# A change to a kernel

A Trainium2 kernel in raw Bass. Each change is traced through the code before it is run; then its result is given, and at the end why.

## The inputs

From the reference program:

~~~python
kernel_name = 'mk_conv_attn_hybrid_d2_conv_nchw128_r2_8d187c'
~~~

The reference program's inputs, by name, type and shape:

~~~text
x: float32 [4, 64, 32, 32]
L0_conv_gamma: float32 [64]
L0_conv_beta: float32 [64]
L0_conv_W_in: float32 [256, 64]
L0_conv_conv_w: float32 [128, 1, 4]
L0_conv_conv_b: float32 [128]
L0_conv_W_x: float32 [36, 128]
L0_conv_W_dt: float32 [128, 4]
L0_conv_b_dt: float32 [128]
L0_conv_A_log: float32 [128, 16]
L0_conv_D_skip: float32 [128]
L0_conv_W_out: float32 [64, 128]
L0_conv_W_p: float32 [64, 64]
L0_conv_b_p: float32 [64]
L0_conv_s1: float32 [1]
L0_conv_s2: float32 [1]
L1_attn_Wq: float32 [64, 64]
L1_attn_Wk: float32 [64, 64]
L1_attn_Wv: float32 [64, 64]
L1_ffn_ffn_w1: float32 [33, 19, 64, 256]
L1_ffn_ffn_b1: float32 [33, 19, 256]
L1_ffn_ffn_w2: float32 [33, 19, 256, 64]
L1_ffn_ffn_b2: float32 [33, 19, 64]
L1_ffn_wq: float32 [33, 19, 64, 64]
L1_ffn_wk: float32 [33, 19, 64, 64]
L1_ffn_wv: float32 [33, 19, 64, 64]
L1_ffn_wo: float32 [33, 19, 64, 64]
L1_ffn_attn_mask: bool [33, 19]
L1_ffn_ffn_mask: bool [33, 19]
~~~

## The kernel

This version passes the check below. Parts that the changes do not touch are left out, as marked.

~~~python
import concourse.bass as bass
from concourse import mybir
from contextlib import ExitStack
FP32 = mybir.dt.float32
BF16 = mybir.dt.bfloat16
I32 = mybir.dt.int32
U32 = mybir.dt.uint32
U8 = mybir.dt.uint8
ALU = mybir.AluOpType
ACT = mybir.ActivationFunctionType
AX = mybir.AxisListType
B, C, L = 4, 64, 1024
DI, NS, DR = 128, 16, 4
NSEQ = 2 * B
NSTEP, NOPS, HID = 33, 19, 256
XW = L + 4
HALF = 512
# ... lines 18 to 20 left out
SCALE = float(C) ** -0.5
IDN, PAIR, CEN, MEAN, CAUS, SELV, IOTA, PERM = 0, 128, 256, 384, 512, 640, 672, 744
CONSTW = PERM + C
MASKW = -(-NSTEP * NOPS // 4)
def atleast(eng, sem, value):
    if not isinstance(value, int) or value > 0:
        eng.wait_ge(sem, value)
# ... lines 28 to 30 left out
class Attention:
    GRP = T2C // 128
    def __init__(self, nc, ctx, w, causal, bufs=None):
        tag = "l1_" if causal else "ex_"
        def sb(name, shape):
            return ctx.enter_context(nc.sbuf_tensor(tag + name, shape, FP32))
        def ps(name, shape):
            return ctx.enter_context(nc.psum_tensor(tag + name, shape, FP32))
        def sem(name):
            return ctx.enter_context(nc.semaphore(tag + name))
# ... lines 41 to 54 left out
        self.turned, self.pts_dve, self.pts_act = sem("turned"), sem("pts_dve"), sem("pts_act")
# ... lines 56 to 58 left out
        for sem, count in counts:
            eng.sem_inc(sem, count)
    def prime_pe(self, pe):
        for sem, count in ((self.q_full, 4), (self.k_full, 4), (self.v_full, 4), (self.s_full, 2 * self.GRP),
                           (self.turned, 4 * self.GRP), (self.o_full, self.GRP)):
            pe.sem_inc(sem, count)
    def prime_act(self, act):
        for sem, count in ((self.q_out, 4), (self.v_act, 2), (self.p_done, 2 * self.GRP), (self.pts_act, 2 * self.GRP), (self.rb_out, self.GRP)):
            act.sem_inc(sem, count)
    def prime_dve(self, dve):
        for sem, count in ((self.k_out, 4), (self.v_dve, 2), (self.nm_done, 2 * self.GRP), (self.pts_dve, 2 * self.GRP),
                           (self.rc_done, self.GRP), (self.o_out, self.GRP)):
# ... lines 71 to 88 left out
        return sum(len(self.halves(v)) for v in range(g)) if self.causal else 2 * g
# ... lines 90 to 103 left out
    def pe_project_v(self, pe, k, src, wv, quads):
        nc = self.nc
        for m in quads:
            atleast(pe, (self.v_dve, self.v_act)[m % 2], 2 * k + m // 2)
            for j in range(4):
                g = 4 * m + j
                last = nc.tensor.matmul((self.ob, self.rb)[m % 2][:, j * 128:(j + 1) * 128],
                                        src[:, g * 128:(g + 1) * 128], wv[:, :], start=True, stop=True)
            last.then_inc(self.v_full, 1)
    def act_project(self, act, k, chunks):
        for c in chunks:
            act.wait_ge(self.q_full, 4 * k + c + 1)
            self.nc.scalar.activation(self.qt[:, c * HALF:(c + 1) * HALF], self.pt[:, 0:HALF], ACT.Copy,
                                      scale=SCALE).then_inc(self.q_out, 1)
# ... lines 118 to 132 left out
    def pe_scores(self, pe, k, g):
# ... lines 134 to 138 left out
        for a in range(0, plain, HALF):
            m = min(HALF, plain - a)
            for r in range(2):
                rows = slice(C * r, C * r + C)
                last = nc.tensor.matmul(self.s[r][:, o + a:o + a + m], self.qt[rows, g * 128:(g + 1) * 128],
# ... lines 144 to 146 left out
        if self.causal:
            for r in range(2):
                rows = slice(C * r, C * r + C)
# ... lines 150 to 154 left out
    def pe_turn(self, pe, k, g, r):
        nc = self.nc
        pe.wait_ge(self.p_done, 2 * (self.GRP * k + g) + r + 1)
        if g == 0 and r == 0 and not self.causal:
            pe.wait_ge(self.q_out, 4 * k + 4)
            pe.wait_ge(self.k_out, 4 * k + 4)
        for h, (a, m) in enumerate(self.halves(g)):
            if r == 0 and not (self.small(g) and self.small(g - 1)):
                atleast(pe, self.pts_act, self.evacs_done(k, g))
            if r == 0 and self.small(g - 1):
                atleast(pe, self.pts_dve, self.evacs_done(k, g))
            if r == 1 and self.small(g):
                atleast(pe, self.pts_act, self.evacs_done(k, g))
            if r == 1 and not self.small(g):
                pe.wait_ge(self.pts_dve, self.evacs_done(k, g) + len(self.halves(g)))
            o = self.turn_start(g, r)
            for j in range(a, a + m, 128):
                last = nc.tensor.transpose(self.pt[:, o + j:o + j + 128], self.p[g % 2][r][:, j:j + 128],
                                           self.w["cst"][:, IDN:IDN + 128])
            last.then_inc(self.turned, 1)
    def pe_values(self, pe, k, g, early=None):
        nc, p, bank = self.nc, g // 8, (self.ob, self.rb)[g % 2]
# ... lines 177 to 191 left out
        for j in range(n):
            for r in range(2):
                last = nc.tensor.matmul(bank[C * r:C * r + C, 0:128], self.vv[:, p * 8 + j, r, :],
# ... lines 195 to 225 left out
    def dve_turned(self, dve, k, g):
        for h, (a, m) in enumerate(self.halves(g)):
            dve.wait_ge(self.turned, self.turns_done(k, g, 0) + h + 1)
            atleast(dve, self.o_full, self.GRP * k + g - 1)
            self.nc.vector.tensor_copy(self.pts[g % 2][0][:, a:a + m], self.pt[:, a:a + m]).then_inc(self.pts_dve, 1)
# ... lines 231 to 270 left out
        bank = (self.ob, self.rb)[g % 2]
# ... lines 272 to 297 left out
def build_all(nc, w, inp, scr, out):
    ctx = ExitStack()
    with ctx:
        def sb(name, shape, dt=FP32):
            return ctx.enter_context(nc.sbuf_tensor(name, shape, dt))
        def ps(name, shape):
# ... lines 304 to 313 stand in the diff
        gate = [gate_all[:, i * L:(i + 1) * L] for i in range(2)]
        dt_all = sb("dt_all", [DI, 2 * L])
        dt = [dt_all[:, i * L:(i + 1) * L] for i in range(2)]
        dtu_all = sb("dtu_all", [DI, 2 * L])
        dtu = [dtu_all[:, i * L:(i + 1) * L] for i in range(2)]
        yg = [sb(f"yg_{i}", [DI, L]) for i in range(2)]
        bcs = [sb(f"bcs_{i}", [128, HALF]) for i in range(2)]
# ... lines 321 to 331 stand in the diff
        b_full, dbu_done, da_done, scan_done = sem("b_full"), sem("dbu_done"), sem("da_done"), sem("scan_done")
        pooled_done, hc_done, hc_used = sem("pooled_done"), sem("hc_done"), sem("hc_used")
        y_free, xm_done = sem("y_free"), sem("xm_done")
        px_full = [sem(f"px_full{h}") for h in range(2)]
        px_free = [sem(f"px_free{h}") for h in range(2)]
        u_done, bc_done = sem("u_done"), sem("bc_done")
# ... lines 338 to 343 stand in the diff
        ident, xs = w["cst"][:, IDN:IDN + 128], w["xs"]
        def half(h):
# ... lines 346 to 357 stand in the diff
        def full(s, piece):
            if s == 0:
                return {X: 1, DT: 2, ADD: 3}[piece]
            return 3 + 5 * (s - 1) + outs_before(s - 1) + piece
        def bc_at(s, h):
            return px[h][:, :] if s else pb[1][:, h * HALF:(h + 1) * HALF]
# ... lines 364 to 367 left out
        def freed(s):
            return 1 + 2 * (s - 1) + outs_before(s - 1) if s else 0
        def freed_out(b):
            return freed(2 * b + 3) + 2 if b < B - 1 else freed(NSEQ)
        cst = w["cst"]
        nat = gate[1][:, :].rearrange("p (s c) -> p s c", c=128)
        NCA, NCB, NBC, NO, NP_, NQ, NK, NV = range(8)
# ... lines 375 to 383 left out
        stats, mv = sb("stats", [128, 2, 2, 6]), sb("mv", [128, 2, 2])
        gm, gdev, grs = sb("gm", [128, 2]), sb("gdev", [128, 2]), sb("grs", [128, 2])
        z0, zn = [dbu[p] for p in range(2)], [hh[p] for p in range(2)]
        sq, sd = [dt[1], u2[1]], [dtu[1], yg[1]]
        aff = [[hc[0], hc[1]], [dt[1], dtu[1]]]
# ... lines 389 to 399 stand in the diff
            sem("gsd_done"), sem("grs_done"), sem("z0_done"), sem("dev_done"), sem("sq_done"), sem("var_done"))
        sd_done, rs_done, zn_done, lo_set, hi_set, aff_done = (
            sem("sd_done"), sem("rs_done"), sem("zn_done"), sem("lo_set"), sem("hi_set"), sem("aff_done"))
        xs_in = [sem(f"xs_in{s}") for s in range(NSEQ)]
# ... lines 404 to 414 left out
        at = Attention(nc, ctx, w, True, bufs)
# ... lines 416 to 450 left out
        wa = [store[:, 128 * i:128 * i + 128] for i in range(4)]
        w1, w2 = store[:, 512:512 + HID], store[:, 768:896].rearrange("p (m c) -> p m c", m=2)
        b1, b2 = store[:, 896:898], store[:, 898:899]
        row, top, idx = store[0:1, 900:932], store[0:1, 932:940], store[0:1, 940:948].bitcast(U32)
        nxt, nxt_i, word = store[0:1, 948:949], store[0:1, 949:950].bitcast(I32), store[0:1, 952:956].bitcast(I32)
        zh = [[[t[:, m * HALF:(m + 1) * HALF] for m in range(2)] for t in pair] for pair in ((hc[1], hc[2]), (cc[2], cc[3]))]
        token = da[2][:, 0:130]
# ... lines 458 to 461 left out
        zeroed, att_loaded, hid_loaded, ffn_loaded = sem("ex_zeroed"), sem("att_loaded"), sem("hid_loaded"), sem("ffn_loaded")
        row_full, pick, word_done, word_read = sem("row_full"), sem("pick"), sem("word_done"), sem("word_read")
        wo_full, h_att, z1_full, zh_act, zh_dve, z2_full, h_ffn = (
# ... lines 465 to 471 stand in the diff
        def run(eng, attend, feed, select=None):
            word_regs = [eng.alloc_register(f"word{i}") for i in range(4)]
# ... lines 474 to 508 left out
        def pe_x(pe, s, h):
            atleast(pe, px_free[h], freed(s))
            if s == 0:
# ... lines 512 to 519 stand in the diff
        def pe_bc(pe, s, h):
            pe.wait_ge(u_done, 2 * s + h + 1)
            if s:
                pe.wait_ge(g_done, 2 * (s - 1) + h + 1)
            else:
                pe.wait_ge(turn_out, len(turns))
            nc.tensor.matmul(bc_at(s, h), w["wbc"][:, :], u2[s % 2][:, half(h)], start=True, stop=True,
                             skip_group_check=True).then_inc(px_full[h] if s else bc0_full[h], 1)
        def pe_dt(pe, s, h):
# ... lines 529 to 534 stand in the diff
            pe.wait_ge(ln_done, 2 * s + h + 1)
            nc.tensor.matmul(px[h][:, :], ident, ex[:, half(h)], start=False, stop=False, skip_group_check=True)
            nc.tensor.matmul(px[h][:, :], ident, rl[:, half(h)], start=False, stop=True,
                             skip_group_check=True).then_inc(px_full[h], 1)
        def pe_gate(pe, q, h):
            if q < LAST:
# ... lines 541 to 553 stand in the diff
                pe.wait_ge(bc_done, 2 * q + 2)
            atleast(pe, scan_done, u - 1)
            for h in range(2):
                last = nc.tensor.matmul(pb[u % 2][:, half(h)], cst[part(h), SELV + n:SELV + n + 1].broadcast_to((C, 128)),
                                        bcs[q % 2][part(h), :], start=True, stop=True)
            last.then_inc(b_full, 1)
        def pe_sum(pe, u):
# ... lines 561 to 567 stand in the diff
                for t in range(2):
                    last = nc.tensor.matmul(py[part(t), half(r)], ident[part(r), part(r)], hc[u % NHC][part(r), half(t)],
                                            start=(n == 0), stop=(n == NS - 1), skip_group_check=True)
                last.then_inc(hc_used, 1)
        def pe_skip(pe, q):
            for r in range(2):
                for t in range(2):
                    nc.tensor.matmul(py[part(t), half(r)], w["dskd"][part(r), part(r)], u2[q % 2][part(r), half(t)],
                                     start=False, stop=False, skip_group_check=True)
# ... lines 577 to 582 stand in the diff
                for h in range(2):
                    at, rows = (s * B + b) * XW + 3 + h * HALF + h, slice(C * h, C * h + C)
                    to = part(b % 2)
                    nc.tensor.matmul(px[h][to, :], w["skip"][rows, s, to], xs[rows, at:at + HALF], start=(s == 0), stop=False, skip_group_check=True)
        def pe_out_late(pe, b):
            to = part(b % 2)
            for r in range(2):
                pe.wait_ge(y_free, 2 * (2 * b + 1) + r + 1)
                for s in range(2):
                    for t in range(2):
                        last = nc.tensor.matmul(px[t][to, :], w["wo"][part(t), part(r)], yg[s][part(t), half(r)],
                                                start=False, stop=(r == 1 and s == 1), skip_group_check=True)
                        if r == 1 and s == 1:
                            last.then_inc(px_full[t], 1)
# ... lines 597 to 603 left out
        WDT = len(early)
# ... lines 605 to 609 left out
        def pe_turn(pe, n):
            if n == 0:
                pe.wait_ge(scaled, 4)
            if n == 2:
                pe.wait_ge(vec_in, 16 * 6)
            if n == 3:
                pe.wait_ge(act_w_in, 16 * 8)
            if n == WDT + 1:
                pe.wait_ge(mixed_done, 7)
            atleast(pe, turn_out, n - 1)
            if n == WDT:
                pe.wait_ge(turn_out, 4)
                nc.tensor.matmul(turn_at(n), nat_x, wdtT, start=True, stop=True).then_inc(turned, 1)
                return
            src, rows, to, _ = turns[n]
            if n == len(turns) - 1:
                pe.wait_ge(s_spread, 2)
            nc.tensor.transpose(turn_at(n, to.shape), src, cst[0:rows, IDN:IDN + rows]).then_inc(turned, 1)
# ... lines 628 to 630 left out
        def pe_dev(pe, p, h):
            pe.wait_ge(z0_done, 2 * p + h + 1)
            nc.tensor.matmul(dev_at[p][h], cst[:, CEN:CEN + 128], z0[p][:, half(h)], start=True, stop=True).then_inc(dev_done, 1)
# ... lines 634 to 675 left out
        def pe_v(pe, m):
            pe.wait_ge(zq_done, 2 * (m // 2) + 2)
            for j in range(4):
                g = 4 * m + j
                last = nc.tensor.matmul(v_at[m][:, j * 128:(j + 1) * 128], zq[:, g * 128:(g + 1) * 128], w["wv1"][:, :],
# ... lines 681 to 745 left out
        def pe_hidden(pe, k, ka, c):
            pe.wait_ge(h_ffn, NCH * (k - 1) + NCH)
            pe.wait_ge(h_att, NCH * (ka - 1) + c + 1)
            for m, used in ((0, zh_act), (1, zh_dve)):
                for r in range(2):
                    pe.wait_ge(used, 2 * (NCH * k + c) + r - 1)
                    rows = slice(C * r, C * r + C)
# ... lines 753 to 756 left out
        def pe_feed(pe, k, ka, e, n, b):
            pe.wait_ge(hid_loaded, HID_LOADS * k + HID_LOADS)
            pe_hidden(pe, k, ka, 0)
            for c in range(NCH):
# ... lines 761 to 770 left out
                for m, made in ((0, zh_act), (1, zh_dve)):
                    pe.wait_ge(made, 2 * (NCH * k + c) + 2)
                    for r in range(2):
                        last = nc.tensor.matmul(py[C * r:C * r + C, col(c % 2)], w2[:, m, :], zh[c % 2][r][m],
                                                start=(m == 0), stop=(m == 1), skip_group_check=True)
                last.then_inc(z2_full, 1)
# ... lines 777 to 780 left out
        def _(pe):
            ea.prime_pe(pe)
# ... lines 783 to 795 stand in the diff
                pe_turn(pe, n)
            for h in range(2):
                pe_x(pe, 0, h)
            for n in range(WDT + 5, len(turns)):
                pe_turn(pe, n)
# ... lines 801 to 803 left out
                pe_bc(pe, 0, h)
            pe_late(pe)
# ... lines 806 to 811 stand in the diff
            pe.wait_ge(sd_done, 4)
            pe_b(pe, 0)
            for u in range(UNITS):
# ... lines 815 to 842 stand in the diff
            pe_sum(pe, UNITS - 2)
            pe_scores(pe, 0)
            pe_sum(pe, UNITS - 1)
            pe_out_late(pe, B - 1)
            at.pe_turn(pe, 0, 0, 0)
# ... lines 848 to 947 left out
        def act_gate(act, q, h):
            act.wait_ge(px_full[h], full_gate(q))
            atleast(act, y_free, 2 * (q - 2) + h + 1)
            nc.scalar.activation(gate[q % 2][:, half(h)], px[h][:, :], ACT.Silu).then_inc(g_done, 1)
        def act_exp(act, u):
# ... lines 953 to 957 left out
            if pooled(u):
                if u == 1:
                    act.wait_ge(bc_done, 2)
# ... lines 961 to 972 stand in the diff
            nc.scalar.activation(w["xm2"][r:r + C, at:at + HALF], px[h][r:r + C, :], ACT.Copy).then_inc(xm_done, 1)
            act.wait_ge(xm_done, 2 * b + h + 1)
            act.sem_inc(px_free[h], 1)
# ... lines 976 to 981 left out
        def act_mid_exp(act, call, c):
            act.wait_ge(ln_sd, nth(call, c) + 1)
            nc.scalar.activation(sd_at(c), sd_at(c), ACT.Exp, scale=-0.5).then_inc(ln_rs, 1)
# ... lines 985 to 1056 left out
        def _(act):
# ... lines 1058 to 1106 left out
            for piece in (act_dt, act_one, act_bc, act_ln):
                for h in range(2):
# ... lines 1109 to 1114 stand in the diff
            for h in range(2):
                act_dt_out(act, 0, h)
            act.wait_ge(small_done, 1)
# ... lines 1118 to 1144 stand in the diff
                act_q(act, c)
            for r in range(2):
                at.act_exp(act, 0, 0, r)
            for h in range(2):
                act_out(act, B - 1, h)
# ... lines 1150 to 1206 left out
        def dve_dtu(dve, s, h):
            dve.wait_ge(dt_done, 2 * s + h + 1)
            if s >= 2:
                dve.wait_ge(pooled_done, NP * (s - 1))
            if s == 1:
                for v in (5, 7):
                    dve.wait_ge(xs_in[v], 32)
            nc.vector.tensor_tensor(dtu[s % 2][:, half(h)], px[h][:, :], u2[s % 2][:, half(h)], ALU.mult).then_inc(dtu_done, 1)
            dve.wait_ge(dtu_done, 2 * s + h + 1)
            dve.sem_inc(px_free[h], 1)
        def dve_unit(dve, u):
            q, n = divmod(u, NS)
            if n == 0:
                dve.wait_ge(dtu_done, 2 * q + 2)
            if pooled(u):
# ... lines 1222 to 1234 stand in the diff
            for h in range(2):
                dve.wait_ge(hc_used, 2 * NS * (q + 1) - 1 + h)
# ... lines 1237 to 1239 left out
                nc.vector.tensor_tensor(yg[q % 2][:, half(h)], py[:, half(h)], gate[q % 2][:, half(h)], ALU.mult).then_inc(y_free, 1)
        def dve_turned(dve, n):
            to, by = (w["wdt"][:, :], 1.0) if n == WDT else turns[n][2:]
            dve.wait_ge(turned, n + 1)
            nc.vector.tensor_scalar(to, turn_at(n, to.shape), by, None, ALU.mult).then_inc(turn_out, 1)
# ... lines 1245 to 1250 left out
        def dve_group(dve, p):
            here = slice(p, p + 1)
            dve.wait_ge(pair_done, p + 1)
            nc.vector.tensor_tensor(gdev[:, here], mv[:, p, 0:1], pg[p][:, 0:1], ALU.subtract).then_inc(gn_chain, 1)
            nc.vector.tensor_copy(gm[:, here], pg[p][:, 0:1]).then_inc(gn_chain, 1)
            dve.wait_ge(gn_chain, 3 * p + 1)
            nc.vector.scalar_tensor_tensor(gdev[:, here], gdev[:, here], gdev[:, here], pg[p][:, 1:2], ALU.mult, ALU.add).then_inc(gn_chain, 1)
        def dve_normed(dve, p, h):
            dve.wait_ge(grs_done, p + 1)
            dve.wait_ge(gn_chain, 3 * p + 3)
            at = p * L + h * HALF
            nc.vector.tensor_scalar(z0[p][:, half(h)], w["xst"][:, at:at + HALF], gm[:, p:p + 1], grs[:, p:p + 1],
                                    ALU.subtract, ALU.mult).then_inc(z0_done, 1)
# ... lines 1264 to 1302 left out
        def finish(dve, g):
            here, temp = slice(g * 128, g * 128 + 128), o[:, (g % 8) * 128:(g % 8) * 128 + 128]
# ... lines 1305 to 1311 stand in the diff
                dve.wait_ge(row_full, 1)
                nc.vector.tensor_copy(row[:, 0:NOPS], px[0][0:1, 256:256 + NOPS]).then_inc(pick, 1)
            at.output(dve, 0, g, temp)
            dve.wait_ge(at.o_out, g + 1)
            nc.vector.tensor_tensor(t2[:, here], temp, t1[:, here], ALU.add).then_inc(t2_done, 1)
        def dve_h(dve, c):
            dve.wait_ge(ln_rs, LN3 + c + 1)
            nc.vector.tensor_tensor(hn[:, col(c)], last_dev[c], last_sd(c), ALU.mult).then_inc(h_att, 1)
# ... lines 1320 to 1383 left out
        @block.vector
        def _(dve):
# ... lines 1386 to 1403 stand in the diff
                dve_zn(dve, 0, h)
                dve_lowered(dve, h)
            for n in range(WDT + 1, WDT + 5):
                dve_turned(dve, n)
            for n in range(WDT + 5, len(turns)):
# ... lines 1409 to 1413 left out
            nc.vector.tensor_tensor(w["bp"][:, :], w["vcol"][:, 0, 5:6], pb[0][:, 128:129], ALU.add).then_inc(wp_out, 1)
            dve.wait_ge(a_exp, 1)
            nc.vector.tensor_scalar(w["aneg"][:, :], w["aneg"][:, :], -1.0, None, ALU.mult).then_inc(small_done, 1)
# ... lines 1417 to 1422 left out
            for u in range(UNITS):
                q, n = divmod(u, NS)
                if n == LAG and q > 0:
                    dve_y(dve, q - 1)
# ... lines 1427 to 1435 stand in the diff
            for c in range(2):
                dve_k(dve, c)
# ... lines 1438 to 1477 left out
                dve_h(dve, c)
            finish(dve, GRP - 1)
# ... lines 1480 to 1493 stand in the diff
            k, q = pool_count(u), u // NS
            pool.wait_ge(bb_in[k % 2], 16 * (k // 2 + 1))
            pool.wait_ge(dtu_done, 2 * q + 2)
            if k >= NDB:
                v = next(v for v in range(u - 1, -1, -1) if pooled(v) and pool_count(v) == k - NDB)
                pool.wait_ge(scan_done, v + 1)
            nc.gpsimd.tensor_tensor(dbu[k % NDB][:, :], bb[k % 2][:, :], dtu[q % 2][:, :], ALU.mult).then_inc(pooled_done, 1)
# ... lines 1501 to 1515 left out
        def pool_codes(pool):
# ... lines 1517 to 1524 left out
            nc.gpsimd.tensor_scalar(flags[:, 1, :], flags[:, 1, :], 2.0, None, ALU.mult).then_inc(code_chain, 1)
# ... lines 1526 to 1528 left out
            nc.gpsimd.tensor_scalar(flags[:, 1, :], flags[:, 0, :], 0.0, 1000.0, ALU.is_equal, ALU.mult).then_inc(code_chain, 1)
# ... lines 1530 to 1532 left out
            nc.gpsimd.tensor_tensor(w["code"][:, 0:n].rearrange("a (b o) -> a b o", o=NOPS),
                                    flags[:, 0, :].rearrange("a (b o) -> a b o", o=NOPS),
                                    cst[0:1, IOTA:IOTA + NSTEP].unsqueeze(2).broadcast_to((1, NSTEP, NOPS)), ALU.add).then_inc(code_chain, 1)
        @block.gpsimd
# ... lines 1537 to 1544 stand in the diff
                s = slice(C * r, C * r + C)
                for slot, name in ((NP_, "W_p"), (NQ, "Wq"), (NK, "Wk"), (NV, "Wv")):
                    pool.dma_start(nat[s, slot, s], inp[name]).then_inc(late_in, 16)
            nc.gpsimd.memset(svec, 1.0).then_inc(s_spread, 1)
            nc.gpsimd.memset(xs[:, :].rearrange("p (s t) -> p s t", t=XW)[:, :, 0:4], 0.0).then_inc(pad_set, 1)
# ... lines 1550 to 1552 left out
            for slot, lo, hi in ((0, 3, 2), (1, 1, 0)):
                for part, tap in ((0, lo), (1, hi)):
                    nc.gpsimd.tensor_scalar(nat2[:, slot, C * part:C * part + C].rearrange("p (y x) -> p y x", y=8), shuffled(win[:, 0, :]),
                                            conv_w[:, tap:tap + 1], None, ALU.mult).then_inc(mixed_done, 1)
# ... lines 1557 to 1573 left out
            pool.wait_ge(turn_out, len(turns))
            for k in range(2):
                rows = slice(C * k, C * k + C)
                for i, at in ((0, IDN + C * k), (1, PERM)):
                    for r in range(2):
                        nc.gpsimd.tensor_scalar(w["skip"][rows, i, C * r:C * r + C], cst[rows, at:at + C],
                                                w["scol"][rows, i:i + 1], None, ALU.mult).then_inc(skip_set, 1)
                pool.wait_ge(skip_set, 4 * k + 4)
            nc.gpsimd.tensor_scalar(w["dskd"][:, :], cst[:, IDN:IDN + 128], w["dsk"][:, :], None, ALU.mult).then_inc(sel_done, 1)
            affine(1, 0)
# ... lines 1584 to 1596 stand in the diff
                pool_sum(pool, c)
                if c < NCH - 1:
# ... lines 1599 to 1622 left out
        def sp_scratch(sp, s):
            sp.wait_ge(bc_done, 2 * s + 2)
            if s >= 2:
                for i in range(NCC):
                    sp.wait_ge(c_in[i], 16 * len([u for u in range(NS * (s - 1)) if u % NCC == i]))
                for i in range(2 if NP else 0):
                    sp.wait_ge(bb_in[i], 16 * ((NP * (s - 1) + 1 - i) // 2))
            for h in range(2):
                sp.dma_start(scr[s % 2, :, half(h)], bcs[s % 2][C * h:C * h + 32, :]).then_inc(scr_in, 16)
        def sp_c(sp, u):
# ... lines 1633 to 1639 stand in the diff
                return
            k, (q, n) = pool_count(u), divmod(u, NS)
            if n < 3:
                sp.wait_ge(scr_in, 32 * (q + 1))
            atleast(sp, pooled_done, k - 1)
            sp.dma_start(bb[k % 2][:, :], scr[q % 2, n:n + 1, :].broadcast_to((128, L))).then_inc(bb_in[k % 2], 16)
        @block.sync
        def _(sp):
            xd = inp["x"].rearrange("(p r) c h w -> p (r c) (h w)", r=2)
            for p in range(2):
                sp.dma_start(w["xst"][:, p * L:(p + 1) * L], xd[p, :, :]).then_inc(x_in[p], 16)
# ... lines 1651 to 1659 left out
            def spread(s):
                b, kind = s // 2, s % 2
                p, rows = b // 2, slice(C * (b % 2), C * (b % 2) + C)
# ... lines 1663 to 1705 left out
        at = 0
# ... lines 1707 to 1727 left out
    same = (r[:, None] // C == r[None, :] // C)
# ... lines 1729 to 1753 left out
~~~

## The check

Each version is built for the chip and then run in the instruction-level simulator with its race detector on. The run must end, and the outputs must be finite and agree with the reference within bounds. A version can fail by a data race, a semaphore race, a deadlock, NaN or inf, wrong values, a read of memory that it has not written, or a refusal by the build. The simulator fills memory that was never written with NaN and refuses most reads of bytes that still belong to an earlier tile.

## Change 1, to the kernel above

~~~diff
--- before.py
+++ after.py
@@ -304,10 +304,10 @@
             return ctx.enter_context(nc.psum_tensor(name, shape, FP32))
         def sem(name):
             return ctx.enter_context(nc.semaphore(name))
-        POOLED = (1, 4, 6, 8, 10, 12, 14)
-        NP = len(POOLED)
-        NHH, NHC, NCC, NDA, NDB, LAG = 4, 3, 4, 3, 2, 3
-        LAST, UNITS, SKIP_AT, AHEAD = NSEQ - 1, NS * NSEQ, 8, 1
+        POOLED, CROSSED = ((1, 3, 6, 8, 11, 13), (1, 3, 5, 8, 10, 13)), ((5, 10, 15), (6, 11, 15))
+        NP = len(POOLED[0])
+        NHH, NHC, NCC, NDA, NDB, LAG = 4, 4, 4, 3, 2, 4
+        LAST, UNITS, SKIP_AT = NSEQ - 1, NS * NSEQ, 8
         u2_all = sb("u2_all", [DI, 2 * L])
         u2 = [u2_all[:, i * L:(i + 1) * L] for i in range(2)]
         gate_all = sb("gate_all", [DI, 2 * L])
@@ -321,11 +321,13 @@
         da = [sb(f"da_{i}", [DI, L]) for i in range(NDA)]
         hh_all = sb("hh_all", [DI, NHH * L])
         hh = [hh_all[:, i * L:(i + 1) * L] for i in range(NHH)]
-        hc = [sb(f"hc_{i}", [DI, L]) for i in range(NHC)]
-        cc = [sb(f"cc_{i}", [DI, L]) for i in range(NCC)]
+        hc_all, cc_all = sb("hc_all", [DI, NHC * L]), sb("cc_all", [DI, NCC * L])
+        hc = [hc_all[:, i * L:(i + 1) * L] for i in range(NHC)]
+        cc = [cc_all[:, i * L:(i + 1) * L] for i in range(NCC)]
         bb = [sb(f"bb_{i}", [DI, L]) for i in range(2 if NP else 0)]
         dbu = [sb(f"dbu_{i}", [DI, L]) for i in range(NDB if NP else 0)]
         ex, rl = sb("ex", [DI, L]), sb("rl", [DI, L])
+        dtu_t, cross, b_t = sb("dtu_t", [128, L]), sb("cross", [128, L]), sb("b_t", [128, 2, L // 128, NS])
         pb = [ps(f"pb_{i}", [DI, L]) for i in range(2)]
         px = [ps(f"px_{h}", [128, HALF]) for h in range(2)]
         py = ps("py", [DI, L])
@@ -338,6 +340,8 @@
         g_done, d_read, e_done, one_done, lost_done, ln_done, dt_done, dtu_done = (
             sem("g_done"), sem("d_read"), sem("e_done"), sem("one_done"), sem("lost_done"),
             sem("ln_done"), sem("dt_done"), sem("dtu_done"))
+        dtu_turned, dtu_t_done, b_turned, b_t_done = sem("dtu_turned"), sem("dtu_t_done"), sem("b_turned"), sem("b_t_done")
+        cross_done, cross_full = sem("cross_done"), sem("cross_full")
         scr_in = sem("scr_in")
         c_in = [sem(f"c_in{i}") for i in range(NCC)]
         bb_in = [sem(f"bb_in{i}") for i in range(2)]
@@ -346,12 +350,28 @@
             return slice(h * HALF, (h + 1) * HALF)
         def part(r):
             return slice(C * r, C * r + C)
+        def shifted(q):
+            return 1 if q == 0 or (q % 2 and q < LAST) else 0
         def pooled(u):
-            return u % NS in POOLED
+            return u % NS in POOLED[shifted(u // NS)]
         def pool_count(u):
-            return NP * (u // NS) + sum(1 for n in POOLED if n < u % NS)
+            return NP * (u // NS) + sum(1 for n in POOLED[shifted(u // NS)] if n < u % NS)
+        def crossed(u):
+            return u % NS in CROSSED[shifted(u // NS)]
+        def cross_count(u):
+            return len(CROSSED[0]) * (u // NS) + sum(1 for n in CROSSED[shifted(u // NS)] if n < u % NS)
+        def cross_step(u):
+            return u - (3 if u % NS == NS - 1 and shifted(u // NS) else 2)
+        def da_count(u):
+            return u - pool_count(u)
         def own_count(u):
-            return u - pool_count(u)
+            return da_count(u) - cross_count(u)
+        def block_at(j):
+            return slice(128 * j, 128 * j + 128)
+        def hc_count(u):
+            if u < 2:
+                return u + 1
+            return 2 + u // 2 if u < UNITS - 2 else u + 3 - UNITS // 2
         def outs_before(q):
             return max(0, (q - 1) // 2)
         X, GATE, BC, DT, ADD = range(1, 6)
@@ -389,11 +409,11 @@
         dev_at = [[t[:, h * HALF:(h + 1) * HALF] for h in range(2)] for t in (pb[0], py)]
         var_at = [[px[h][:, :] for h in range(2)], [pb[0][:, h * HALF:(h + 1) * HALF] for h in range(2)]]
         pg = [dev_at[p][0][:, 0:2] for p in range(2)]
-        ones_set, pad_set, nat_set = sem("ones_set"), sem("pad_set"), sem("nat_set")
+        ones_set, pad_set = sem("ones_set"), sem("pad_set")
         cst_in, win_in, vec_in, act_w_in, late_in, s_in = (
             sem("cst_in"), sem("win_in"), sem("vec_in"), sem("act_w_in"), sem("late_in"), sem("s_in"))
         x_in = [sem(f"x_in{p}") for p in range(2)]
-        scaled, turned, turn_out, s_spread, vec_used = sem("scaled"), sem("turned"), sem("turn_out"), sem("s_spread"), sem("vec_used")
+        scaled, turned, turn_out, s_spread = sem("scaled"), sem("turned"), sem("turn_out"), sem("s_spread")
         a_exp, stats_done, aggr_done, pair_done, gn_chain = (
             sem("a_exp"), sem("stats_done"), sem("aggr_done"), sem("pair_done"), sem("gn_chain"))
         gsd_done, grs_done, z0_done, dev_done, sq_done, var_done = (
@@ -465,7 +485,7 @@
             sem("wo_full"), sem("h_att"), sem("z1_full"), sem("zh_act"), sem("zh_dve"), sem("z2_full"), sem("h_ffn"))
         fin_done, fin_last, first_stored, stored, passed = (
             sem("fin_done"), sem("fin_last"), sem("first_stored"), sem("stored"), sem("passed"))
-        token_done, token_set = sem("token_done"), sem("token_set")
+        token_done = sem("token_done")
         ATT_LOADS, HID_LOADS, FFN_LOADS = 8 * 16, 3 * 16, 3 * 16
         RUNS = (4, 3, 3)
         PICK = 9
@@ -512,8 +532,10 @@
                 pe.wait_ge(lo_set, h + 1)
                 pe.wait_ge(hi_set, h + 1)
                 pe.wait_ge(rs_done, h + 1)
-            elif h == 0:
-                pe.wait_ge(xs_in[s], 32)
+            else:
+                if h == 0:
+                    pe.wait_ge(xs_in[s], 32)
+                pe.wait_ge(dtu_t_done, 2 * (s - 1) + h + 1)
             at = xs_at(s) + h * HALF
             nc.tensor.matmul(px[h][:, :], w["wca"][:, s % 2, :], xs[:, at + 3:at + 3 + HALF], start=True, stop=False)
             nc.tensor.matmul(px[h][:, :], w["wcb"][:, s % 2, :], xs[:, at + 1:at + 1 + HALF], start=False, stop=True).then_inc(px_full[h], 1)
@@ -529,6 +551,8 @@
             pe.wait_ge(u_done, 2 * s + h + 1)
             if s:
                 pe.wait_ge(px_free[h], freed(s) + 1)
+                if h == 1:
+                    pe.wait_ge(b_t_done, s + 1)
             nc.tensor.matmul(px[h][:, :], w["wdt"][:, :], u2[s % 2][:, half(h)], start=True, stop=False,
                              skip_group_check=True).then_inc(px_full[h], 1)
         def pe_dt_add(pe, s, h):
@@ -541,13 +565,39 @@
                 pe.wait_ge(u_done, 2 * (q + 1) + h + 1)
             else:
                 pe.wait_ge(px_free[h], freed(NSEQ))
+                pe.wait_ge(dtu_t_done, 2 * q + h + 1)
             rows = part(h)
             for t in range(2):
                 at = xs_at(q) + t * HALF + 3 + h
                 last = nc.tensor.matmul(px[h][part(t), :], w["wg"][rows, q % 2, rows], xs[rows, at:at + HALF], start=True, stop=True)
             last.then_inc(px_full[h], 1)
+        def b_turned_at(s):
+            return (px[1] if s else pb[1])[:, 0:HALF]
+        def pe_b_t(pe, s):
+            if s:
+                pe.wait_ge(px_free[1], freed(s) + 1)
+            else:
+                pe.wait_ge(bc_done, 2)
+            for j in range(4):
+                last = nc.tensor.transpose(b_turned_at(s)[:, block_at(j)], bcs[s % 2][:, block_at(j)], ident)
+            last.then_inc(b_turned, 1)
+        def pe_dtu_t(pe, s):
+            for h in range(2):
+                pe.wait_ge(px_free[h], freed(s) + 2 if s else 1)
+                for j in range(4):
+                    last = nc.tensor.transpose(px[h][:, block_at(j)], dtu[s % 2][:, block_at(4 * h + j)], ident)
+                last.then_inc(dtu_turned, 1)
+        def pe_cross(pe, u):
+            atleast(pe, scan_done, u - 1)
+            pe.wait_ge(cross_done, cross_count(u) + 1)
+            for j in range(8):
+                last = nc.tensor.transpose(pb[u % 2][:, block_at(j)], cross[:, block_at(j)], ident)
+            last.then_inc(cross_full, 1)
         def pe_b(pe, u):
             if u >= UNITS or pooled(u):
+                return
+            if crossed(u):
+                pe_cross(pe, u)
                 return
             q, n = divmod(u, NS)
             if n == 0:
@@ -561,7 +611,7 @@
             if u < 0:
                 return
             q, n = divmod(u, NS)
-            pe.wait_ge(hc_done, u + 1)
+            pe.wait_ge(hc_done, hc_count(u))
             for r in range(2):
                 if n == 0:
                     atleast(pe, y_free, 2 * (q - 1) + r + 1)
@@ -577,6 +627,8 @@
         def pe_out_early(pe, b):
             for h in range(2):
                 pe.wait_ge(px_free[h], freed_out(b))
+                if b < B - 1:
+                    pe.wait_ge(dtu_t_done, 2 * (2 * b + 3) + h + 1)
                 if b == B - 1:
                     pe.wait_ge(g_done, 2 * LAST + h + 1)
             for s in range(2):
@@ -783,13 +835,15 @@
             ea.prime(pe, (wo_full, NCH), (z1_full, 4 * NCH), (z2_full, NCH))
             pe.wait_ge(cst_in, 16)
             pe_pair(pe, 0)
-            for n in range(WDT + 1):
+            for h in range(2):
+                pe_dev(pe, 0, h)
+            for n in range(2):
                 pe_turn(pe, n)
-            for h in range(2):
-                pe_dev(pe, 0, h)
             pe_pair(pe, 1)
             for h in range(2):
                 pe_var(pe, 0, h)
+            for n in range(2, WDT + 1):
+                pe_turn(pe, n)
             for h in range(2):
                 pe_dev(pe, 1, h)
             for n in range(WDT + 1, WDT + 5):
@@ -806,6 +860,7 @@
             pe_wp(pe)
             for h in range(2):
                 pe_var(pe, 1, h)
+            pe_b_t(pe, 0)
             for h in range(2):
                 pe_dt_add(pe, 0, h)
             pe.wait_ge(sel_done, 1)
@@ -815,28 +870,34 @@
                 q, n = divmod(u, NS)
                 pe_b(pe, u + 1)
                 pe_sum(pe, u - LAG)
+                o = shifted(q)
+                if u == 0:
+                    pe_dtu_t(pe, 0)
                 for h in range(2):
                     if q < LAST:
-                        if n == 0:
+                        if n == o:
                             pe_x(pe, q + 1, h)
-                        if n == 3:
+                        if n == 3 + o:
                             pe_bc(pe, q + 1, h)
-                        if n == 5:
+                        if n == 5 + o and h == 0:
+                            pe_b_t(pe, q + 1)
+                        if n == 5 + h + o:
                             pe_dt(pe, q + 1, h)
-                        if n == 8 + h:
+                        if n == 10 + h + o:
                             pe_dt_add(pe, q + 1, h)
-                    if n == 1:
+                        if n == 13 + o and h == 0:
+                            pe_dtu_t(pe, q + 1)
+                    if n == 1 + o:
                         pe_gate(pe, q, h)
-                    if q % 2 == 0 and q > 0:
-                        if n == 13 and h == 0:
-                            pe_out_early(pe, q // 2 - 1)
-                        if n == 14 and h == 0:
-                            pe_out_late(pe, q // 2 - 1)
+                    if q % 2 == 0 and q > 0 and n == 15 and h == 0:
+                        pe_out_early(pe, q // 2 - 1)
+                        pe_out_late(pe, q // 2 - 1)
                     if n == 5 and h == 0:
                         pe_skip(pe, q)
                 if q == LAST:
                     pe_first_pair(pe, n)
             pe_qk(pe, 0)
+            pe_sum(pe, UNITS - 4)
             pe_first_pair(pe, NS)
             pe_sum(pe, UNITS - 3)
             pe_qk(pe, 1)
@@ -961,12 +1022,28 @@
                 atleast(act, scan_done, u - 1)
                 to = pb[u % 2]
             else:
-                k = own_count(u)
+                k = da_count(u)
                 if k >= NDA:
-                    behind = next(v for v in range(u - NDA, -1, -1) if not pooled(v) and own_count(v) == k - NDA)
+                    behind = next(v for v in range(u - NDA, -1, -1) if not pooled(v) and da_count(v) == k - NDA)
                     act.wait_ge(scan_done, behind + 1)
                 to = da[k % NDA]
             nc.scalar.activation(to[:, :], dt[q % 2][:, :], ACT.Exp, scale=w["aneg"][:, n:n + 1]).then_inc(da_done, 1)
+        def act_dtu_t(act, s):
+            atleast(act, cross_done, cross_count(NS * s))
+            for h in range(2):
+                act.wait_ge(dtu_turned, 2 * s + h + 1)
+                nc.scalar.activation(dtu_t[:, half(h)], px[h][:, :], ACT.Copy).then_inc(dtu_t_done, 1)
+        def act_b_t(act, s):
+            act.wait_ge(b_turned, s + 1)
+            nc.scalar.activation(b_t[:, s % 2, :, :], b_turned_at(s).rearrange("p (j r) -> p j r", r=C)[:, :, 0:NS], ACT.Copy).then_inc(b_t_done, 1)
+        def act_cross(act, u):
+            q, n = divmod(u, NS)
+            act.wait_ge(b_t_done, q + 1)
+            act.wait_ge(dtu_t_done, 2 * q + 2)
+            atleast(act, cross_full, cross_count(u))
+            for j in range(8):
+                last = nc.scalar.activation(cross[:, block_at(j)], dtu_t[:, block_at(j)], ACT.Copy, scale=b_t[:, q % 2, 2 * (j % 4) + j // 4, n:n + 1])
+            last.then_inc(cross_done, 1)
         def act_out(act, b, h):
             act.wait_ge(px_full[h], full_out(b))
             r, at = C * (b % 2), (b // 2) * L + h * HALF
@@ -1109,6 +1186,7 @@
                     piece(act, 0, h)
             for h in range(2):
                 log(1, h)
+            act_b_t(act, 0)
             act.preload_act_table_set("exp_and_others")
             for h in range(2):
                 inverse(1, h)
@@ -1118,27 +1196,37 @@
             act_exp(act, 0)
             for u in range(UNITS):
                 q, n = divmod(u, NS)
-                if u == 0 or n != AHEAD + 1:
+                o = shifted(q)
+                if n != 2 + o:
                     act_exp(act, u + 1)
-                if n == AHEAD:
+                if n == 1 + o:
                     act_exp(act, u + 2)
+                if u == 0:
+                    act_dtu_t(act, 0)
                 for h in range(2):
+                    if q % 2 and q > 1 and n == 0:
+                        act_out(act, q // 2 - 1, h)
                     if q < LAST:
-                        if n == 1:
+                        if n == 1 + o:
                             act_x(act, q + 1, h)
-                        if n == 4:
+                        if n == 4 + o:
                             act_bc(act, q + 1, h)
-                        if n == 6 + h:
+                        if n == 6 + o and h == 0:
+                            act_b_t(act, q + 1)
+                        if n == 6 + h + o:
                             act_dt(act, q + 1, h)
                             act_one(act, q + 1, h)
-                        if n == 8:
+                        if n == 9 + o:
                             act_ln(act, q + 1, h)
-                        if n == 9 + h:
+                        if n == 11 + h + o:
                             act_dt_out(act, q + 1, h)
-                    if n == 2:
+                        if n == 14 + o and h == 0:
+                            act_dtu_t(act, q + 1)
+                    if n == 2 + o:
                         act_gate(act, q, h)
-                    if q % 2 == 0 and q > 0 and n == 15:
-                        act_out(act, q // 2 - 1, h)
+                for v in range(u + 2, u + 4):
+                    if v < UNITS and crossed(v) and cross_step(v) == u:
+                        act_cross(act, v)
                 if q == LAST:
                     act_first_pair(act, n)
             for c in range(2):
@@ -1222,13 +1310,16 @@
                 dve.wait_ge(pooled_done, pool_count(u) + 1)
                 decay, drive = pb[u % 2], dbu[pool_count(u) % NDB]
             else:
-                k = own_count(u)
-                dve.wait_ge(b_full, k + 1)
-                nc.vector.tensor_tensor(pb[u % 2][:, :], pb[u % 2][:, :], dtu[q % 2][:, :], ALU.mult).then_inc(dbu_done, 1)
-                dve.wait_ge(dbu_done, k + 1)
-                decay, drive = da[k % NDA], pb[u % 2]
+                if crossed(u):
+                    dve.wait_ge(cross_full, cross_count(u) + 1)
+                else:
+                    k = own_count(u)
+                    dve.wait_ge(b_full, k + 1)
+                    nc.vector.tensor_tensor(pb[u % 2][:, :], pb[u % 2][:, :], dtu[q % 2][:, :], ALU.mult).then_inc(dbu_done, 1)
+                    dve.wait_ge(dbu_done, k + 1)
+                decay, drive = da[da_count(u) % NDA], pb[u % 2]
             dve.wait_ge(da_done, u + 1)
-            atleast(dve, hc_done, u - NHH + 1)
+            atleast(dve, hc_done, hc_count(u - NHH))
             nc.vector.tensor_tensor_scan(hh[u % NHH][:, :], decay[:, :], drive[:, :], 0.0,
                                          ALU.mult, ALU.add).then_inc(scan_done, 1)
         def dve_y(dve, q):
@@ -1305,7 +1396,7 @@
             if g == 6:
                 dve.wait_ge(at.rb_out, g + 1)
                 dve.wait_ge(token_done, 3)
-                dve.wait_ge(token_set, 1)
+                dve.wait_ge(zeroed, len(wa) + 1)
                 nc.vector.tensor_tensor(token[:, 0:1], px[0][:, 256:257], token[:, 129:130], ALU.mult).then_inc(token_done, 1)
             if g == 8:
                 dve.wait_ge(at.rb_out, g + 1)
@@ -1386,18 +1477,20 @@
             ea.prime_dve(dve)
             ea.prime(dve, (h_ffn, NCH), (zh_dve, 2 * NCH))
             dve_stats(dve, 0)
+            dve_group(dve, 0)
+            for h in range(2):
+                dve_normed(dve, 0, h)
             dve.wait_ge(win_in, 16 * 3)
             for slot, lo, hi in ((NCA, 3, 2), (NCB, 1, 0)):
                 for part, tap in ((0, lo), (1, hi)):
                     nc.vector.tensor_scalar(nat[:, slot, C * part:C * part + C], win[:, 0, :],
                                             conv_w[:, tap:tap + 1], None, ALU.mult).then_inc(scaled, 1)
-            dve_group(dve, 0)
             dve_stats(dve, 1)
-            for h in range(2):
-                dve_normed(dve, 0, h)
-            for n in range(WDT + 1):
+            for n in range(2):
                 dve_turned(dve, n)
             dve_group(dve, 1)
+            for n in range(2, WDT + 1):
+                dve_turned(dve, n)
             for h in range(2):
                 dve_normed(dve, 1, h)
             for h in range(2):
@@ -1427,9 +1520,9 @@
                 dve_unit(dve, u)
                 for h in range(2):
                     if q < LAST:
-                        if n == 7 + h:
+                        if n == 7 + h + shifted(q):
                             dve_lost(dve, q + 1, h)
-                        if n == 9 + h:
+                        if n == 11 + h + shifted(q):
                             dve_dtu(dve, q + 1, h)
                 if q == LAST:
                     dve_first_pair(dve, n)
@@ -1480,14 +1573,16 @@
             for c in (2, 3):
                 dve_h(dve, c)
             run(dve, dve_attend, dve_feed, dve_select)
-        def pool_hc(pool, u):
-            pool.wait_ge(scan_done, u + 1)
-            pool.wait_ge(c_in[u % NCC], 16 * (u // NCC + 1))
+        def pool_hc(pool, u, count):
+            pool.wait_ge(scan_done, u + count)
+            for v in range(u, u + count):
+                pool.wait_ge(c_in[v % NCC], 16 * (v // NCC + 1))
             if u < 2:
                 for v in ((2,), (1, 3))[u]:
                     pool.wait_ge(xs_in[v], 32)
-            atleast(pool, hc_used, 2 * (u - NHC + 1))
-            nc.gpsimd.tensor_tensor(hc[u % NHC][:, :], hh[u % NHH][:, :], cc[u % NCC][:, :], ALU.mult).then_inc(hc_done, 1)
+            atleast(pool, hc_used, 2 * (u + count - NHC))
+            here = slice(u % NHC * L, (u % NHC + count) * L)
+            nc.gpsimd.tensor_tensor(hc_all[:, here], hh_all[:, here], cc_all[:, here], ALU.mult).then_inc(hc_done, 1)
         def pool_drive(pool, u):
             if u >= UNITS or not pooled(u):
                 return
@@ -1537,8 +1632,8 @@
         def _(pool):
             nc.gpsimd.memset(w["eps"][:, :], EPS).then_inc(ones_set, 1)
             nc.gpsimd.memset(w["mone"][:, :], -1.0).then_inc(ones_set, 1)
-            nc.gpsimd.memset(nat[:, NP_:NV + 1, :], 0.0).then_inc(nat_set, 1)
-            pool.wait_ge(nat_set, 1)
+            nc.gpsimd.memset(nat[:, NP_:NV + 1, :], 0.0).then_inc(ones_set, 1)
+            pool.wait_ge(ones_set, 3)
             for i, name in ((0, "s1"), (1, "s2")):
                 pool.dma_start(sval[i:i + 1, :], inp[name].rearrange("(a c) -> a c", a=1)).then_inc(s_in, 16)
             for r in range(2):
@@ -1584,13 +1679,19 @@
             affine(1, 1)
             for u in range(2):
                 pool_drive(pool, u)
-            for u in range(UNITS):
-                pool_drive(pool, u + 2)
-                pool_hc(pool, u)
+            for u in range(0, UNITS, 2):
+                if u in (0, UNITS - 2):
+                    for v in (u, u + 1):
+                        pool_drive(pool, v + 2)
+                        pool_hc(pool, v, 1)
+                else:
+                    for v in (u, u + 1):
+                        pool_drive(pool, v + 2)
+                    pool_hc(pool, u, 2)
             pool.wait_ge(hc_used, 2 * UNITS)
             for t in wa:
                 nc.gpsimd.memset(t, 0.0).then_inc(zeroed, 1)
-            nc.gpsimd.memset(token[:, 0:128], 0.0).then_inc(token_set, 1)
+            nc.gpsimd.memset(token[:, 0:128], 0.0).then_inc(zeroed, 1)
             pool_codes(pool)
             for c in range(NCH):
                 pool.wait_ge(h_att, c + 1)
@@ -1633,7 +1734,7 @@
             q, n = divmod(u, NS)
             if n == 0:
                 sp.wait_ge(scr_in, 32 * (q + 1))
-            atleast(sp, hc_done, u - NCC + 1)
+            atleast(sp, hc_done, hc_count(u - NCC))
             sp.dma_start(cc[u % NCC][:, :], scr[q % 2, NS + n:NS + n + 1, :].broadcast_to((128, L))).then_inc(c_in[u % NCC], 16)
         def sp_b(sp, u):
             if u >= UNITS or not pooled(u):
~~~

### Trace

1. Hunks in order.
- Constants: two `POOLED` and two `CROSSED` tables, NP 7→6, NHC 3→4, LAG 3→4.
- `hc`, `cc` become slices of `hc_all`, `cc_all`; new SBUF `dtu_t`, `cross`, `b_t`.
- Six new semaphores; `nat_set`, `vec_used`, `token_set` removed.
- Helpers `shifted`, `crossed`, `cross_count`, `cross_step`, `da_count`, `hc_count`.
- `pe_x`, `pe_gate`, `pe_out_early` gain `dtu_t_done` waits; `pe_dt` gains `b_t_done`.
- New `pe_b_t`, `pe_dtu_t`, `pe_cross` (transposes into `px`, `pb`).
- PE and DVE prologues reordered; PE, ACT, DVE loops rescheduled; extra `pe_sum(pe, UNITS - 4)`.
- New `act_dtu_t`, `act_b_t`, `act_cross`; `dve_unit` gains a crossed branch.
- `pool_hc` works in pairs; `hc_done` waits use `hc_count`; `ones_set`, `zeroed` take over removed counts.

2. SBUF growth per partition: fourth `hc` 4096 B, `dtu_t` 4096, `cross` 4096, `b_t` 2·8·16·4 = 1024; 13312 B. Printed [128,1024] buffers after the change: u2 2, gate 2, dt 2, dtu 2, yg 2, bcs 1, da 3, hh 4, hc 4, cc 4, bb 2, dbu 2, ex/rl 2, dtu_t, cross = 34 × 4 KiB = 136 KiB, plus `xs` of at least 8·1028·4 = 32896 B. The other allocations are left out, so the total cannot be formed. No PSUM tensor is added.

3. Semaphores: six added, three removed, net +3. The total is not printed. Any remaining use of `vec_used` or `nat_set` would lie in omitted lines.

4. `hc_count`, UNITS = 128. Pool increments: u=0→1, u=1→2, pair (2,3)→3, pair (124,125)→64, 126→65, 127→66. Formula: `2 + u // 2` gives 3 for u=2,3 and 64 for 125; `u + 3 - 64` gives 65, 66. They agree. For u<0, `u + 1` ≤ 0 is skipped by `atleast`. Pairs start at even u, so `here` is slots 0–1 or 2–3, and NHH = NHC = NCC = 4 keeps the three slices aligned.

5. Does pairing deadlock? `pool_hc(u, 2)` waits `hc_used >= 2(u-2)`, sums through unit u−3, issued in PE step u+1 after `pe_b(u+2)`, which waits `scan_done >= u+1`. Scan u needs `hc_count(u-4)`, an earlier pair. `pe_sum(u-4)` in step u needs pair (u−4,u−3): scans to u−3 and sums to u−7, issued in step u−3. Pool issues `pool_drive(u+2)`, `pool_drive(u+3)` first. At n=14 these are units 0 and 1 of q+1; unit 1 is pooled and waits `dtu_done >= 2(q+1)+2`, made after DVE unit 12+o ≤ 13. That scan needs `hc_count(u-5)`, already issued. No cycle. The loop sums through 123; the tail sums 124 to 127.

6. `px` order in an unshifted q, s=q+1. PE: n=0 `pe_x`, 1 gate, 3 `pe_bc`, 5 `pe_b_t` then `pe_dt(h=0)`, 6 `pe_dt(h=1)`, 10/11 add, 13 `pe_dtu_t`, 15 out. The `px_full` increments per h stay X, GATE, BC, DT, ADD, then out; the transposes use their own semaphores, so `full` holds.
- `pe_b_t` overwrites `px[1]` after `px_free[1] >= freed(s)+1`, the count that `pe_dt` already uses for the BC evacuation. It reads both halves of `bcs`; `act_bc` runs h=0 before h=1, and ScalarE's queue is strict FIFO by the Trainium skill, "PSUM — Partial Sum Buffer". The lines of `act_bc` are left out.
- `pe_dt(h=1)` waits `b_t_done >= s+1`, which is `act_b_t(s)` (s=0 gives 1). Closed.
- ACT n=6, loop h=0: `act_b_t`, then `act_dt(h=0)` on `px[0]`; h=1 comes at n=7, after PE n=6. No circular wait.

7. Does the transpose into `px[1]` disturb the `pe_dt`/`pe_dt_add` group? `pe_b_t` precedes `pe_dt(h=1)` with `start=True`; `pe_dtu_t` waits `freed(s)+2`, which `dve_dtu` raises after its read of `px[h]`. No other PE instruction writes the bank inside the group. For s=0 the count 1 matches `freed(1) = 1`.

8. Next writers of `px` after `act_dtu_t(s)` (counts 2s+1, 2s+2): `pe_x(s+1)` waits `2s+h+1`; `pe_out_early(b)` at q=2b+2 waits `2(2b+3)+h+1`, s=q+1, issued at ACT n=14; the last gate waits `2·7+h+1`. All match. `freed_out(0) = freed(3)+2 = 7` is met by `dve_dtu(3)`; `freed(4) = 1+6+1 = 8` needs `act_out(0)`, now at ACT q=3 n=0, and `pe_x(4)` sits at n=1 as `shifted(3) = 1`. `act_out(2)` at q=7 n=0 frees for the gate at n=1: `freed(8) = 1+14+3 = 18`, reached. `act_out` waits for `pe_out_late` at PE q=2 n=15, which waits `y_free` of sequence 1, made at DVE q=2 n=4.

9. Crossed units. Unshifted 5, 10, 15 are issued at ACT steps 3, 8, 13; shifted 6, 11, 15 at steps 4, 9, 12. The range `u+2..u+3` covers both offsets, and no crossed index is pooled. `act_cross(v)` waits `cross_full >= cross_count(v)` before rewriting `cross`; `pe_cross(v)` runs in PE step v−1, waits `cross_done` and `scan_done >= v-1` before writing `pb[v % 2]`. ACT step v−2 needs only `act_exp(v-1)`, which waits at most scan v−3. DVE waits `cross_full`. `act_dtu_t(s)` waits `cross_done >= 3s`; the third cross of q is issued at step 13 or 12, before step 14+o. `b_t[:, s % 2]` is rewritten two sequences later, after that wait. `own_count` now counts only `b_full` units, and `pe_cross` does not raise `b_full`.

10. Is `dtu[s % 2]` rewritten while `pe_dtu_t(s)` reads it? `dve_dtu(s+2)` waits `dt_done`, which follows `px_full` from `pe_dt_add(s+2)`, later matmuls in program order on PE.

11. Values. `dtu_t[t', 128j + d] = dtu[d, 128j + t']`. `bcs[C·h + r, t]` holds row r at time 512h+t, by `sp_scratch`. Transposed block j has column 128j+64h+r, so the `r=C` view index is 2j+h. Time block J has h = J//4, j = J%4, index `2*(J % 4) + J // 4`, as written. Scaling per partition and transposing back gives dtu·B_n. All 128 `bcs` partitions were already read by `pe_b`. The scale is an fp32 SBUF [128,1] pointer; each transpose writes 128 fp32 columns inside one bank.

12. Merged counts. `ones_set` reaches 3 only with all three Pool memsets; smaller waits by other engines are left out, and the increments keep their order ahead of the new one. `zeroed`: four `wa` memsets, then the token memset gives 5 = `len(wa) + 1`. Any later increments would be in omitted lines.

13. Prologue. PE pair0, dev0, turns 0–1, pair1, var0, turns 2..WDT; DVE stats0, group0, normed0, scaled, stats1, turned 0–1, group1, turned 2... Each wait meets an earlier producer. `pe_dev(0)` writes `pb[0]`, aliased by `pg[0]`; `z0_done` follows `gn_chain >= 3`. Where `turn_at` points is left out. `pe_b_t(0)` writes `pb[1]` after `bc_done >= 2`; the first pooled `act_exp(1)` writes `pb[1]` at ACT step 0. `act_b_t(0)` reads it earlier on the same queue, and no printed wait names `b_t_done` before that write; `act_cross` waits on it only at step 4. `act_dt_out` and `small_done` waits stand between, their bodies omitted.

14. No printed line gives a certain fault: counts, indices and schedule agree. Possible faults, ranked: SBUF or semaphore limit at build (steps 2, 3), then the same-queue read-then-write of `pb[1]` (step 13). The riskiest new access is the transposes into `px[h]`, closed by `pe.wait_ge(dtu_t_done, 2 * (s - 1) + h + 1)` and `pe.wait_ge(b_t_done, s + 1)`. The forecast is a pass.

Verdict before the run: it passes the check (chance of passing: 62 in 100).

### Result

The version passed the check. It also gave the right result on a Trainium2 chip.

## Why change 1 passed

A near version failed with a data race:

~~~text
PsumBankConflict: PSUM bank conflict (core 0): PE WRITE(pb_1) and the earlier PE WRITE(pb_1) both use PSUM bank 2, partitions 0-31, and nothing orders them: the earlier instruction is PE instruction #41 and engine PE is only synchronized with PE instructions through #35. PSUM collision: two Tensor Engine matmuls from different row tiles (stationary operands at SBUF partitions 0 and 64, tiling mode 32x128) write the same PSUM bank quadrant (partitions 0-127 and 0-127) without ordering. The PE array runs different row tiles of one tiling mode concurrently; on trn2 this is NRT error 1004 (PSUM_COLLISION) at 4 or more fp32 columns per matmul and silently wrong sums at 1-2 columns.
[cut]
~~~

From that version to this one:

~~~diff
--- before.py
+++ after.py
@@ -573,5 +573,5 @@
             last.then_inc(px_full[h], 1)
         def b_turned_at(s):
-            return (px[1] if s else pb[1])[:, 0:256].rearrange("p (j r) -> p j r", r=32)
+            return (px[1] if s else pb[1])[:, 0:HALF]
         def pe_b_t(pe, s):
             if s:
@@ -579,7 +579,6 @@
             else:
                 pe.wait_ge(bc_done, 2)
-            for j in range(8):
-                rows = slice(C * (j // 4), C * (j // 4) + 32)
-                last = nc.tensor.transpose(b_turned_at(s)[:, j, :], bcs[s % 2][rows, block_at(j % 4)], cst[rows, IDN + rows.start:IDN + rows.stop])
+            for j in range(4):
+                last = nc.tensor.transpose(b_turned_at(s)[:, block_at(j)], bcs[s % 2][:, block_at(j)], ident)
             last.then_inc(b_turned, 1)
         def pe_dtu_t(pe, s):
@@ -1031,4 +1030,5 @@
             nc.scalar.activation(to[:, :], dt[q % 2][:, :], ACT.Exp, scale=w["aneg"][:, n:n + 1]).then_inc(da_done, 1)
         def act_dtu_t(act, s):
+            atleast(act, cross_done, cross_count(NS * s))
             for h in range(2):
                 act.wait_ge(dtu_turned, 2 * s + h + 1)
@@ -1036,5 +1036,5 @@
         def act_b_t(act, s):
             act.wait_ge(b_turned, s + 1)
-            nc.scalar.activation(b_t[:, s % 2, :, :], b_turned_at(s)[:, :, 0:NS], ACT.Copy).then_inc(b_t_done, 1)
+            nc.scalar.activation(b_t[:, s % 2, :, :], b_turned_at(s).rearrange("p (j r) -> p j r", r=C)[:, :, 0:NS], ACT.Copy).then_inc(b_t_done, 1)
         def act_cross(act, u):
             q, n = divmod(u, NS)
@@ -1043,5 +1043,5 @@
             atleast(act, cross_full, cross_count(u))
             for j in range(8):
-                last = nc.scalar.activation(cross[:, block_at(j)], dtu_t[:, block_at(j)], ACT.Copy, scale=b_t[:, q % 2, j, n:n + 1])
+                last = nc.scalar.activation(cross[:, block_at(j)], dtu_t[:, block_at(j)], ACT.Copy, scale=b_t[:, q % 2, 2 * (j % 4) + j // 4, n:n + 1])
             last.then_inc(cross_done, 1)
         def act_out(act, b, h):
~~~

It holds because `pe_b_t` turns `bcs` with four full transposes, `bcs[s % 2][:, block_at(j)]` against `ident`. Each spans all 128 partitions, so there is one row tile.

The near version issued eight 32-row transposes with `rows = slice(C * (j // 4), C * (j // 4) + 32)`: j=0..3 from partition 0, j=4..7 from partition 64. All eight wrote columns 0:256 of `pb[1]` for s=0 (`px[1]` for later s), 1 KiB of one 2 KiB bank, with no wait among them. This fits the message: `pb_1`, operands at partitions 0 and 64, mode 32x128. The message does not name the function; instructions #41 and later are likely these transposes for s=0.

The rule comes from the Trainium skill, "PSUM — Partial Sum Buffer", and the message agrees with it. Different row tiles must not access one bank at once, and queue order does not keep them apart. With 32 fp32 columns per write the chip would likely raise error 1004 (not run).

`pe_b` also writes `pb` from partitions 0 and 64, in both versions. There `half(h)` gives each row tile its own bank.

The wider transpose puts time block J at view index `2 * (j % 4) + j // 4`. `act_cross` uses that index, which keeps the values right. The diff also adds the `cross_done` wait in `act_dtu_t`, which the printed message does not concern.

The trace in hindsight. Steps 4–9 (counts, `px` waits) and 11 (128-column transposes, index 2j+h) carried the pass. The trace never tested the new PE writes for a collision between row tiles, which the near version shows to be the sharp risk; it named the `px[h]` waits instead. Steps 2, 3, 6, 12 and 13 rested on left-out lines. The result settles the SBUF and semaphore limits at build. It also settles, for this run, the read of `pb[1]` by `act_b_t(0)` before `act_exp(1)` writes it: the detector reported nothing, and the ordering lines are not printed.

To carry over. When a change adds PE transposes or matmuls whose operands start at different SBUF partitions (0 and 64 here), check which PSUM bank each one writes. Where different row tiles of one tiling mode would write one bank and quadrant, give them separate banks, put a wait or an explicit drain between them, or do the work as full 128-row instructions with the reader's index adjusted.
